# A change to a kernel

A Trainium2 kernel in raw Bass. Each change is traced through the code before it is run; then its result is given, and at the end why.

## The inputs

From the reference program:

~~~python
kernel_name = 'mk_xattn_ffn_d1_seqx_r8_46d9ff'
~~~

The reference program's inputs, by name, type and shape:

~~~text
x: float32 [64, 64, 128]
ctx_2048: float32 [64, 64, 256]
mask_BxS2_fk1: float32 [64, 64]
L0_xattn_W_src: float32 [256, 256]
L0_xattn_b_src: float32 [256]
L0_xattn_W_tgt: float32 [128, 128]
L0_xattn_b_tgt: float32 [128]
L0_xattn_W_out: float32 [128, 256]
L0_xattn_b_out: float32 [128]
L0_ffn_w_gate: float32 [352, 128]
L0_ffn_w_up: float32 [352, 128]
L0_ffn_w_down: float32 [128, 352]
~~~

## The kernel

This version passes the check below. Parts that the changes do not touch are left out, as marked.

~~~python
from contextlib import ExitStack
import concourse.bass as bass
from concourse import mybir
F32 = mybir.dt.float32
BF16 = mybir.dt.bfloat16
ALU = mybir.AluOpType
ACT = mybir.ActivationFunctionType
AX = mybir.AxisListType
P = 128
B, S, D = 64, 64, 128
C = 256
I = 352
H, HD = 8, 16
BLK = 16
TILES = 4
GT = TILES * P
NG = B * S // GT
NT = NG * TILES
PAIRS = H // 2
SUB = PAIRS - 1
IP = 384
NB_X, NB_H = D // BLK, I // BLK
WP = 88
WR = I // WP
WBLK = 2 * WR * NB_X
WALL = WBLK + IP // BLK
UNITS = NT // 2
LAST_U = UNITS - 1
D_BY_ACT = (NG - 3, NG - 2)
LAG = 7
EPS = 1e-5
BIG = 1e30
FLOOR = 1.0 + 2.0 ** -20
MAGIC = 2.0 ** 22
SIXTH_UP = (1.0 + 2.0 ** -22) / 6.0
SIX_DOWN = 6.0 * (1.0 - 2.0 ** -22)
PAD = 6e-12
TINY, TINY_UP = 1e-12, 1e-12 * (1.0 + 2.0 ** -22)
def on(g):
    return 0 <= g < NG
def evacuations():
    place = {}
    for m in range(NT + LAG + 1):
        if m % TILES == 1 and on(m // TILES + 1):
            place["x", m // TILES + 1] = len(place)
        if 0 <= m - LAG < NT:
            place["h", m - LAG] = len(place)
    return place
def xattn_ffn(nc, x, ctxT, mask_pairs, mask_rows, WsT, bkvq, WtT, WoT, bo, wg, wu, wd, out):
    with ExitStack() as ctx:
        def sb(name, shape, dt=F32):
            return ctx.enter_context(nc.sbuf_tensor(name, shape, dt))
        def sem(name):
            return ctx.enter_context(nc.semaphore(name))
# ... lines 55 to 110 left out
        a_pair = ctx.enter_context(nc.psum_tensor("a_pair", [P, 2, 512], F32))
        bank = {i: ctx.enter_context(nc.psum_tensor(f"bank{i}", [P, 512], F32)) for i in (0, 1, 4, 5, 6, 7)}
# ... lines 113 to 153 left out
        def tiles(g):
            return slice(g * TILES, (g + 1) * TILES)
        def past(eng, semaphore, value):
            if value > 0:
                eng.wait_ge(semaphore, value)
        def load_pairs(eng, p, t, loaded):
            eng.dma_start(mask_b[32 * p:32 * p + 2, t, :].rearrange("b n s -> b (n s)"),
                          mask_pairs[:, t.start * S:t.stop * S]).then_inc(loaded, 16)
# ... lines 162 to 164 left out
            def load_x(g):
                sp.dma_start(x_all[:, tiles(g), :], x_tiles[:, tiles(g), :]).then_inc(ld_x[g], 16)
            def load_c(g):
                past(sp, pe_v, g - 3)
                sp.dma_start(cT[g % 4][:, :, :], cT_halves[:, :, g * GT:(g + 1) * GT]).then_inc(ld_c[g], 16)
            def load_m(g):
                t = slice(g * GT, (g + 1) * GT)
                sp.dma_start(mask_bc[:, t], mask_rows[:, t].to_broadcast([P, GT])).then_inc(ld_m[g], 16)
            def store(g):
                sp.wait_ge(yo_ok[g], 1)
                sp.dma_start(out_tiles[:, tiles(g), :], y_out[g % 2][:, :, :]).then_inc(out_d[g % 2], 16)
            def store_last(part, t):
                sp.wait_ge(yo_ok[NG - 1], part)
                sp.dma_start(out_tiles[:, NT - TILES + t.start:NT - TILES + t.stop, :],
                             y_out[1][:, t, :]).then_inc(out_d[1], 16)
# ... lines 180 to 211 left out
        def _(pool):
            def rstd1_first():
                pool.wait_ge(aggr1, 1)
                nc.gpsimd.tensor_scalar(ve1[:, tiles(0)], mv1[:, tiles(0), 1], EPS, 1.0, ALU.add, ALU.mult).then_inc(var1, 1)
                pool.wait_ge(var1, 1)
                nc.gpsimd.tensor_tensor(rs1[:, tiles(0)], ve1[:, tiles(0)], minus_half[:, :], ALU.pow).then_inc(rstd1, 1)
            def rstd1_of(g):
                pool.wait_ge(aggr1, g + 1)
                nc.gpsimd.tensor_scalar(ve1[:, tiles(g)], mv1[:, tiles(g), 1], EPS, 1.0, ALU.add, ALU.mult).then_inc(var1, 1)
                nc.gpsimd.tensor_scalar(nm1[:, tiles(g)], mv1[:, tiles(g), 0], -1.0, 0.0, ALU.mult, ALU.add).then_inc(nm1_ok, 1)
                pool.wait_ge(var1, g + 1)
                nc.gpsimd.tensor_tensor(rs1[:, tiles(g)], ve1[:, tiles(g)], minus_half[:, :], ALU.pow).then_inc(rstd1, 1)
                pool.wait_ge(rstd1, g + 1)
                pool.wait_ge(nm1_ok, g)
                nc.gpsimd.tensor_tensor(nb1[:, tiles(g)], nm1[:, tiles(g)], rs1[:, tiles(g)], ALU.mult).then_inc(nb1_ok, 1)
            def rstd2_of(g):
                pool.wait_ge(aggr2, g + 1)
                nc.gpsimd.tensor_scalar(ve2[:, tiles(g)], mv2[:, tiles(g), 1], EPS, 1.0, ALU.add, ALU.mult).then_inc(var2, 1)
                nc.gpsimd.tensor_scalar(nm2[:, tiles(g)], mv2[:, tiles(g), 0], -1.0, 0.0, ALU.mult, ALU.add).then_inc(nm2_ok, 1)
                pool.wait_ge(var2, g + 1)
                nc.gpsimd.tensor_tensor(rs2[:, tiles(g)], ve2[:, tiles(g)], minus_half[:, :], ALU.pow).then_inc(rstd2, 1)
            def xn2_of(g):
                pool.wait_ge(rstd2, g + 1)
                pool.wait_ge(nm2_ok, g + 1)
                pool.wait_ge(x2_ok, g + 1)
                past(pool, am2_ok, g)
                past(pool, y2_ok, g)
                for j in range(TILES):
                    n = g * TILES + j
                    last = nc.gpsimd.tensor_scalar(xn2[:, j * NB_X:(j + 1) * NB_X, :].rearrange("p n k -> p (n k)"),
                                                   x_all[:, n, :], nm2[:, n:n + 1], rs2[:, n:n + 1], ALU.add, ALU.mult)
                last.then_inc(xn2_ok, 1)
            def scales2_of(g):
                pool.wait_ge(am2_ok, g + 1)
                past(pool, iv2_ok, g)
                nc.gpsimd.tensor_scalar(up2[:, :], am2[:, :], SIXTH_UP, TINY_UP, ALU.mult, ALU.max).then_inc(up2_ok, 1)
                past(pool, xq_ok, g)
                nc.gpsimd.tensor_scalar(sc2[:, :], am2[:, :], -1.0 / 6.0, -TINY, ALU.mult, ALU.min).then_inc(sc2_ok, 1)
            def weights_product(c):
                b = w_thirds[c]
                pool.wait_ge(wr_ok, c + 1)
                nc.gpsimd.tensor_tensor(w_all[:, b, :], wq_u[:, b, :],
                                        wq_nsc[:, b].unsqueeze(2).to_broadcast([P, b.stop - b.start, BLK]),
                                        ALU.mult).then_inc(wq_ok, 1)
            def add_bias(g):
                pool.wait_ge(bo_ok, 1)
                pool.wait_ge(xn_ok, g + 1)
                xs = x_all[:, tiles(g), :]
                nc.gpsimd.tensor_tensor(xs, xs, b_out[:, :, :].to_broadcast([P, TILES, D]), ALU.add).then_inc(xb_ok, 1)
            def expand_reciprocals(g):
                pool.wait_ge(rd_ok, g + 1)
                past(pool, pe_rd, g)
                nc.gpsimd.tensor_copy(rden_bc[:, :, :].rearrange("r j (h d) -> r (j h) d", d=HD),
                                      rden[:, :, :, :].rearrange("r j p e -> r (j p e)").unsqueeze(2).to_broadcast(
                                          [P, TILES * H, HD])).then_inc(rb_ok, 1)
            def y_of(g):
                pool.wait_ge(iv2_ok, g + 1)
                past(pool, r2_ok, g)
                nc.gpsimd.tensor_tensor(y2[:, :, :], xn2[:, :, :],
                                        iv2[:, :].unsqueeze(2).to_broadcast([P, TILES * NB_X, BLK]),
                                        ALU.mult).then_inc(y2_ok, 1)
            def xq_of(g):
                pool.wait_ge(r2_ok, g + 1)
                pool.wait_ge(sc2_ok, g + 1)
                nc.gpsimd.tensor_tensor(xq_all[:, tiles(g), :].rearrange("p t (n k) -> p (t n) k", k=BLK),
                                        r2[:, :, :],
                                        sc2[:, :].unsqueeze(2).to_broadcast([P, TILES * NB_X, BLK]),
                                        ALU.mult).then_inc(xq_ok, 1)
            nc.gpsimd.memset(ident[:, :], 0.0).then_inc(c_zero, 1)
            nc.gpsimd.memset(neg_ident[:, :], 0.0).then_inc(c_zero, 1)
            nc.gpsimd.memset(sel[:, :, :], 0.0).then_inc(c_zero, 1)
            nc.gpsimd.memset(minus_half[:, :], -0.5).then_inc(c_zero, 1)
            pool.wait_ge(c_zero, 4)
            nc.gpsimd.affine_select(out=ident[:, :], in_=ident[:, :], compare_op=ALU.not_equal, fill=1.0,
                                    base=0, pattern=[[-1, P]], channel_multiplier=1).then_inc(c_id, 1)
            nc.gpsimd.affine_select(out=neg_ident[:, :], in_=neg_ident[:, :], compare_op=ALU.not_equal, fill=-1.0,
                                    base=0, pattern=[[-1, P]], channel_multiplier=1).then_inc(c_id, 1)
            nc.gpsimd.affine_select(out=sel[0:2, :, :], in_=sel[0:2, :, :], compare_op=ALU.not_equal, fill=1.0,
                                    base=0, pattern=[[-1, 2], [0, S]], channel_multiplier=1).then_inc(c_id, 1)
            for s in range(2):
                nc.gpsimd.memset(val[s][:, :, :, :, :], 0.0).then_inc(v_zero, 1)
            rstd1_first()
            pool.wait_ge(ld_mb0, 16 * PAIRS)
            pool.wait_ge(mb_zero, 1)
            nc.gpsimd.tensor_scalar(neg_mask[:, tiles(0), :], mask_b[:, tiles(0), :], BIG, -BIG,
                                    ALU.mult, ALU.add).then_inc(nm_ok, 1)
            rstd1_of(1)
            pool.wait_ge(ld_mb, 16 * PAIRS)
            pool.wait_ge(mb_zero, 2)
            nc.gpsimd.tensor_scalar(neg_mask[:, TILES:, :], mask_b[:, TILES:, :], BIG, -BIG,
                                    ALU.mult, ALU.add).then_inc(nm_ok, 1)
            for i in range(2):
                nc.gpsimd.memset(hq[i][:, :, I:IP], 0.0).then_inc(hq_zero, 1)
                nc.gpsimd.memset(hh[i][:, :, BLK:BLK + 1], PAD).then_inc(pad_ok, 1)
            def attn_step(k):
                g1, g2, g4, g5 = k, k - 1, k - 3, k - 4
                if on(g4):
                    rstd2_of(g4)
                    xn2_of(g4)
                if on(g5):
                    xq_of(g5)
                if on(g4):
                    scales2_of(g4)
                if k == 1:
                    pool.wait_ge(wiv_ok, 1)
                    nc.gpsimd.tensor_tensor(wq_y[:, :, :], w_all[:, :, :],
                                            wq_iv[:, :].unsqueeze(2).to_broadcast([P, WALL, BLK]),
                                            ALU.mult).then_inc(wy_ok, 1)
                    rstd1_of(2)
                if on(g1) and g1 > 1:
                    add_bias(g1)
                if on(g4):
                    y_of(g4)
                if on(g2):
                    expand_reciprocals(g2)
                if k == 1:
                    add_bias(0)
                    add_bias(1)
                    rstd1_of(3)
                if 0 <= k - 4 < 3:
                    weights_product(k - 4)
                if on(g1 + 2) and k > 1:
                    rstd1_of(g1 + 2)
            for k in range(NG + 1):
                attn_step(k)
            rstd2_of(NG - 2)
            xn2_of(NG - 2)
            def y_unit(u):
                i = u % 2
                pool.wait_ge(ivh_ok, u + 1)
                pool.wait_ge(h_ok, 2 * u + 2)
                past(pool, rh_ok, u - 1)
                nc.gpsimd.tensor_tensor(yh[i][:, :, :], hh[i][:, :, 0:BLK],
                                        ivh[i][:, :].unsqueeze(2).to_broadcast([P, 2 * NB_H, BLK]),
                                        ALU.mult).then_inc(yh_ok, 1)
            def h_scales(u):
                pool.wait_ge(amh_ok, u + 1)
                past(pool, hq_ok, u - 3)
                nc.gpsimd.tensor_scalar(sch[u % 4][:, :], amh[u % 2][:, :], -1.0 / 6.0, -TINY,
                                        ALU.mult, ALU.min).then_inc(sch_ok, 1)
            def hq_unit(u):
                i = u % 2
                pool.wait_ge(rh_ok, u + 1)
                pool.wait_ge(sch_ok, u + 1)
                past(pool, pe_t, t_place["h", 2 * u - 3] + 1 if u >= 2 else 0)
                nc.gpsimd.tensor_tensor(hq[i][:, :, 0:I].rearrange("p t (n k) -> p t n k", k=BLK),
                                        rh[i][:, :, :].rearrange("p (t n) k -> p t n k", t=2),
                                        sch[u % 4][:, :].rearrange("p (t n) -> p t n", t=2).unsqueeze(3).to_broadcast(
                                            [P, 2, NB_H, BLK]),
                                        ALU.mult).then_inc(hq_ok, 1)
            def y_tile(t):
                pool.wait_ge(ivh_ok, UNITS)
                pool.wait_ge(h_ok, NT)
                pool.wait_ge(rh_ok, LAST_U - 1)
                b = slice(t * NB_H, (t + 1) * NB_H)
                nc.gpsimd.tensor_tensor(yh[1][:, b, :], hh[1][:, b, 0:BLK],
                                        ivh[1][:, b].unsqueeze(2).to_broadcast([P, NB_H, BLK]), ALU.mult).then_inc(yt_ok, 1)
            def hq_first_tile():
                pool.wait_ge(rt_ok, 1)
                pool.wait_ge(sch_ok, UNITS)
                pool.wait_ge(pe_t, t_place["h", NT - 5] + 1)
                nc.gpsimd.tensor_tensor(hq[1][:, 0, 0:I].rearrange("p (n k) -> p n k", k=BLK), rh[1][:, 0:NB_H, :],
                                        sch[LAST_U % 4][:, 0:NB_H].unsqueeze(2).to_broadcast([P, NB_H, BLK]),
                                        ALU.mult).then_inc(hqt_ok[0], 1)
            def residual_sum(g):
                pool.wait_ge(d_ok, D_BY_ACT.index(g) + 1)
                ys = y_out[g % 2][:, :, :]
                nc.gpsimd.tensor_tensor(ys, ys, x_all[:, tiles(g), :], ALU.add).then_inc(yo_ok[g], 1)
            for u in range(UNITS + 2):
                if 0 <= u - 2 < LAST_U:
                    hq_unit(u - 2)
                if u == 5:
                    xq_of(NG - 2)
                if u < UNITS:
                    h_scales(u)
                if u < LAST_U:
                    y_unit(u)
                if u == LAST_U:
                    y_tile(0)
                    y_tile(1)
                if u == UNITS + 1:
                    hq_first_tile()
                    residual_sum(D_BY_ACT[0])
                    residual_sum(D_BY_ACT[1])
                if u == 0:
                    xq_of(NG - 3)
                if u == 1:
                    scales2_of(NG - 2)
                if u == 2:
                    y_of(NG - 2)
                if u == 5:
                    rstd2_of(NG - 1)
                if u == 6:
                    xn2_of(NG - 1)
                if u == 7:
                    scales2_of(NG - 1)
                if u == 8:
                    y_of(NG - 1)
                if u == 10:
                    xq_of(NG - 1)
        @block.scalar
        def _(act):
            def normalise1(g):
                act.wait_ge(nb1_ok, g)
                act.wait_ge(ld_x[g], 16)
                past(act, pe_xnT, g - 1)
                for j in range(TILES):
                    n = g * TILES + j
                    last = nc.scalar.activation(xn[g % 2][:, j, :], x_all[:, n, :], ACT.Identity,
                                                bias=nb1[:, n:n + 1], scale=rs1[:, n:n + 1])
                last.then_inc(xn_ok, 1)
            def v_evac(g):
                s = g % 2
                act.wait_ge(pe_v, g + 1)
                past(act, pe_av, g - 1)
                act.wait_ge(v_zero, 2)
                vp = w0[:, :].rearrange("r (t p e d) -> r t p e d", t=TILES, p=PAIRS, e=2)
                for b in range(2):
                    for e in range(2):
                        last = nc.scalar.copy(val[s][64 * e:64 * e + 64, :, b, :, HD * e:HD * (e + 1)],
                                              vp[64 * b:64 * b + 64, :, :, e, :])
                last.then_inc(v_ok, 1)
            def av_evac(g):
                act.wait_ge(pe_av, g + 1)
                past(act, updT_ok, g)
                nc.scalar.copy(updU[:, :], (av_bank if g < NG - 1 else last_av)[:, :]).then_inc(av_ok, 1)
            def xnT_evac(g):
                act.wait_ge(pe_xnT, g + 1)
                past(act, pe_o, g - 2)
                nc.scalar.copy(xnT[g % 3][:, :], w0[:, :]).then_inc(xnT_ok, 1)
            def k_evac(g, e):
                act.wait_ge(pe_k, g + 1)
                past(act, pe_s, g - 1)
                act.wait_ge(c_bk, 1)
                evac = nc.scalar.activation(k_bd[g % 2][:, e, :], w1[:, :], ACT.Identity,
                                            bias=bk_of[:, e:e + 1], scale=head_of[:, e:e + 1])
                evac.then_inc(k_ok, 1)
            def exp(g, p):
                n = g * PAIRS + p
                pr = prob[g % 2][p][:, :, :].rearrange("p j c -> p (j c)")
                if p == SUB:
                    act.wait_ge(sub_ok, g + 1)
                    nc.scalar.activation(pr, pr, ACT.Exp, scale=float(HD) ** -0.5).then_inc(p_ok, 1)
                    return
                act.wait_ge(pe_mm, g * SUB + p + 1)
                past(act, pe_T, n + 1 - 2 * PAIRS)
                past(act, sum_ok, n + 1 - 2 * PAIRS)
                nc.scalar.activation(pr, s_bank[p][:, :], ACT.Exp, scale=float(HD) ** -0.5).then_inc(p_ok, 1)
            def probT_evac(g, p):
                act.wait_ge(pe_T, g * PAIRS + p + 1)
                past(act, pe_av, g)
                nc.scalar.copy(probT[p][:, :, :].rearrange("p j c -> p (j c)"), s_bank[p][:, :]).then_inc(pT_ok, 1)
            def y2_abs(g):
                act.wait_ge(y2_ok, g + 1)
                past(act, r2_ok, g)
                nc.scalar.activation(a2[:, :, :], y2[:, :, :], ACT.Abs, scale=MAGIC).then_inc(a2_ok, 1)
            def weight_evac(c):
                act.wait_ge(w_t, c + 1)
                if c < 2:
                    nc.scalar.copy(guT[:, c, :], av_bank[:, 0:I]).then_inc(w_sb, 1)
                else:
                    nc.scalar.copy(wdT[:, :, :].rearrange("p c n -> p (c n)"), av_bank[:, 0:IP]).then_inc(w_sb, 1)
            def x0_evac():
                act.wait_ge(pe_x0, 1)
                nc.scalar.copy(xqT[0][:, :], w1[:, :]).then_inc(x0_ok, 1)
            def silu(n):
                act.wait_ge(pe_g, n + 1)
                past(act, h_ok, n - 1)
                nc.scalar.activation(sg[n % 2][:, :], gu_bank[2 * n % 3][:, 0:I], ACT.Silu).then_inc(sg_ok, 1)
            act.dma_start(b_kvq[:, :], bkvq).then_inc(ld_b, 16)
            act.dma_start(wsT[:, :, :], WsT.rearrange("(c p) o -> p c o", p=P)).then_inc(ld_ws, 16)
            act.wait_ge(mb_zero, 1)
            for p in range(PAIRS // 2, PAIRS):
                load_pairs(act, p, slice(0, TILES), ld_mb0)
            act.dma_start(wtT[:, :], WtT).then_inc(ld_wt, 16)
            act.wait_ge(c_zero, 4)
            nc.scalar.activation(warm[:, :], minus_half[:, :], ACT.Exp)
            act.wait_ge(mb_zero, 2)
            for p in range(PAIRS):
                load_pairs(act, p, slice(TILES, NT), ld_mb)
            def attn_step(k):
                g1, g2, g3, g4 = k, k - 1, k - 2, k - 3
                if on(g1) and k > 1:
                    normalise1(g1)
                if 0 <= k - 6 < 3:
                    weight_evac(k - 6)
                if on(g2):
                    v_evac(g2)
                if k == 0:
                    xnT_evac(0)
                    k_evac(0, 0)
                    k_evac(0, 1)
                    normalise1(1)
                if on(g3):
                    av_evac(g3)
                if on(g1) and k > 0:
                    xnT_evac(g1)
                    if k == 2:
                        act.wait_ge(wy_ok, 1)
                        for b in w_thirds:
                            nc.scalar.activation(wq_a[:, b, :], wq_y[:, b, :], ACT.Abs, scale=MAGIC).then_inc(wa_ok, 1)
                    k_evac(g1, 0)
                if k == NG:
                    x0_evac()
                if on(g2):
                    exp(g2, 0)
                    exp(g2, 1)
                    exp(g2, 2)
                    if k < NG:
                        probT_evac(g2, 0)
                    exp(g2, 3)
                    if k == NG:
                        probT_evac(g2, 0)
                        nc.scalar.activation(warm[:, :], minus_half[:, :], ACT.Silu)
                    probT_evac(g2, 1)
                    probT_evac(g2, 2)
                if on(g1) and k > 0:
                    k_evac(g1, 1)
                if on(g2):
                    probT_evac(g2, 3)
                if on(g4) and g4 < NG - 3:
                    y2_abs(g4)
            for k in range(NG + 1):
                attn_step(k)
            def h_abs(u):
                act.wait_ge(yh_ok, u + 1)
                past(act, rh_ok, u)
                nc.scalar.activation(ah, yh[u % 2][:, :, :].rearrange("p (t n) k -> p t (n k)", t=2), ACT.Abs,
                                     scale=MAGIC).then_inc(ah_ok, 1)
            def xqT_evac(g):
                place = t_place["x", g]
                act.wait_ge(pe_t, place + 1)
                past(act, pe_u, (g - 1) * TILES)
                nc.scalar.copy(xqT[g % 2][:, :], t_bank[place % 2][:, :]).then_inc(t_ok, 1)
            def hT_evac(n):
                place = t_place["h", n]
                act.wait_ge(pe_t, place + 1)
                past(act, pe_dn, n - 1)
                nc.scalar.copy(hT[n % 2][:, :, :].rearrange("p c t -> p (c t)"),
                               t_bank[place % 2][:, 0:IP]).then_inc(t_ok, 1)
            def h_inverse(u):
                act.wait_ge(ivr_ok, u + 1)
                past(act, yh_ok, u - 1)
                nc.scalar.activation(ivh[u % 2][:, :], ivr[u % 2][:, :], ACT.Copy, scale=SIX_DOWN).then_inc(ivh_ok, 1)
            def abs_tile(t):
                act.wait_ge(yt_ok, t + 1)
                act.wait_ge(h_ok, NT)
                nc.scalar.activation(at_bank[t][:, 0:I], yh[1][:, t * NB_H:(t + 1) * NB_H, :].rearrange("p n k -> p (n k)"),
                                     ACT.Abs, scale=MAGIC).then_inc(at_ok, 1)
            def down_evac(g):
                act.wait_ge(pe_dn, (g + 1) * TILES)
                past(act, out_d[g % 2], 16 * (g // 2))
                nc.scalar.copy(y_out[g % 2][:, :, :].rearrange("p t d -> p (t d)"), d_bank[:, :]).then_inc(d_ok, 1)
            for m in range(NT + LAG + 1):
                if m >= NT and (m - LAG - 1) % TILES == 0 and (m - LAG - 1) // TILES - 1 in D_BY_ACT:
                    down_evac((m - LAG - 1) // TILES - 1)
                if m < NT:
                    silu(m)
                if m % 2 == 0 and 0 < m < NT:
                    h_inverse(m // 2 - 1)
                if m == 0:
                    y2_abs(NG - 3)
                    av_evac(NG - 1)
                if m % TILES == 1 and on(m // TILES + 1):
                    xqT_evac(m // TILES + 1)
                if m == 8:
# ... lines 578 to 582 left out
                if m == NT:
                    h_inverse(LAST_U)
                if m % 2 and 0 <= (m - 3) // 2 < LAST_U:
                    h_abs((m - 3) // 2)
                if m == 2 * LAST_U + 3:
# ... lines 588 to 590 left out
        def _(dve):
# ... lines 592 to 595 left out
            def stats(g, st, mv, st_ok, ag_ok):
                for j in range(TILES):
                    n = g * TILES + j
                    last = nc.vector.bn_stats(st[:, n, :], x_all[:, n, :])
                last.then_inc(st_ok, 1)
                dve.wait_ge(st_ok, g + 1)
                for j in range(TILES):
                    n = g * TILES + j
                    last = nc.vector.bn_aggr(mv[:, n, :], st[:, n, :])
                last.then_inc(ag_ok, 1)
            def stats1(g):
                dve.wait_ge(ld_x[g], 16)
                stats(g, st1, mv1, stat1, aggr1)
            def normalise_first():
                dve.wait_ge(rstd1, 1)
                dve.wait_ge(aggr1, 1)
                for j in range(TILES):
                    last = nc.vector.tensor_scalar(xn[0][:, j, :], x_all[:, j, :], mv1[:, j, 0:1], rs1[:, j:j + 1],
                                                   ALU.subtract, ALU.mult)
                last.then_inc(xn_ok, 1)
            def stats2(g):
                dve.wait_ge(x2_ok, g + 1)
                stats(g, st2, mv2, stat2, aggr2)
            def q_masked(g):
                dve.wait_ge(pe_q, g + 1)
                dve.wait_ge(ld_m[g], 16)
                if g == 0:
                    dve.wait_ge(ld_b, 16)
                past(dve, pe_s, g - 1)
                nc.vector.scalar_tensor_tensor(out=q_m[g % 2][:, :], in0=w0[:, :], scalar=b_q,
                                               in1=mask_bc[:, g * GT:(g + 1) * GT],
                                               op0=ALU.add, op1=ALU.mult).then_inc(qm_ok, 1)
            def row_max(g, p):
                n = g * PAIRS + p
                dve.wait_ge(pe_s, g + 1)
                past(dve, *((sub_ok, g) if p == SUB else (pe_mm, (g - 1) * SUB + p + 1)))
                nc.vector.tensor_reduce(mx[p][:, :, :].rearrange("r j e -> r (j e)"),
                                        s_bank[p][:, :].rearrange("r (h s) -> r h s", s=S),
                                        AX.X, ALU.max).then_inc(mx_ok, 1)
            def minus_max(g):
                n = g * PAIRS + SUB
                dve.wait_ge(mx_ok, n + 1)
                past(dve, pe_T, n + 1 - 2 * PAIRS)
                past(dve, sum_ok, n + 1 - 2 * PAIRS)
                nc.vector.tensor_tensor(prob[g % 2][SUB][:, :, :].rearrange("r j (e s) -> r (j e) s", s=S),
                                        s_bank[SUB][:, :].rearrange("r (h s) -> r h s", s=S),
                                        mx[SUB][:, :, :].rearrange("r j e -> r (j e)").unsqueeze(2).to_broadcast(
                                            [P, 2 * TILES, S]),
                                        ALU.subtract).then_inc(sub_ok, 1)
            def row_sum(g, p):
                dve.wait_ge(p_ok, g * PAIRS + p + 1)
                past(dve, rd_ok, g)
                nc.vector.tensor_reduce(den[:, :, p, :], prob[g % 2][p][:, :, :].rearrange("r j (e s) -> r j e s", e=2),
                                        AX.X, ALU.add).then_inc(sum_ok, 1)
            def reciprocals(g):
                dve.wait_ge(sum_ok, (g + 1) * PAIRS)
                past(dve, rb_ok, g)
                nc.vector.reciprocal(rden[:, :, :, :], den[:, :, :, :]).then_inc(rd_ok, 1)
            def update(g):
                dve.wait_ge(av_ok, g + 1)
                dve.wait_ge(pe_rd, g + 1)
                past(dve, pe_o, g)
                nc.vector.tensor_tensor(updT[:, :], o_bank[:, :], updU[:, :], ALU.mult).then_inc(updT_ok, 1)
            def x2_add(g):
                dve.wait_ge(pe_o, g + 1)
                dve.wait_ge(xb_ok, g + 1)
                xs = x_all[:, tiles(g), :]
                nc.vector.tensor_tensor(xs, o_bank[:, :].rearrange("p (t d) -> p t d", t=TILES), xs, ALU.add).then_inc(x2_ok, 1)
            def block_max(g):
                dve.wait_ge(xn2_ok, g + 1)
                past(dve, up2_ok, g)
                past(dve, sc2_ok, g)
                nc.vector.tensor_reduce(am2[:, :], xn2[:, :, :], AX.X, ALU.max,
                                        apply_absolute_value=True).then_inc(am2_ok, 1)
            def block_reciprocal(g):
                dve.wait_ge(up2_ok, g + 1)
                past(dve, y2_ok, g)
                nc.vector.reciprocal(iv2[:, :], up2[:, :]).then_inc(iv2_ok, 1)
            def s3_round(g):
                dve.wait_ge(a2_ok, g + 1)
                dve.wait_ge(y2_ok, g + 1)
                nc.vector.scalar_tensor_tensor(out=u2[:, :, :], in0=a2[:, :, :], scalar=FLOOR * MAGIC, in1=y2[:, :, :],
                                               op0=ALU.max, op1=ALU.add).then_inc(u2_ok, 1)
                dve.wait_ge(u2_ok, g + 1)
                past(dve, xq_ok, g)
                nc.vector.scalar_tensor_tensor(out=r2[:, :, :], in0=a2[:, :, :], scalar=FLOOR * MAGIC, in1=u2[:, :, :],
                                               op0=ALU.max, op1=ALU.subtract).then_inc(r2_ok, 1)
            def weights_scales():
                dve.wait_ge(ld_fw, 16 * 3)
                dve.wait_ge(w_zero, 2)
                nc.vector.tensor_reduce(wq_am[:, :], w_all[:, :, :], AX.X, ALU.max,
                                        apply_absolute_value=True).then_inc(wam_ok, 1)
                dve.wait_ge(wam_ok, 1)
                nc.vector.tensor_scalar(wq_up[:, :], wq_am[:, :], SIXTH_UP, TINY_UP, ALU.mult, ALU.max).then_inc(wup_ok, 1)
                nc.vector.tensor_scalar(wq_nsc[:, :], wq_am[:, :], -1.0 / 6.0, -TINY, ALU.mult, ALU.min).then_inc(wam_ok, 1)
                dve.wait_ge(wup_ok, 1)
                nc.vector.reciprocal(wq_iv[:, :], wq_up[:, :]).then_inc(wiv_ok, 1)
            def weights_round_up(c):
                b = w_thirds[c]
                dve.wait_ge(wy_ok, 1)
                dve.wait_ge(wa_ok, c + 1)
                nc.vector.scalar_tensor_tensor(out=wq_u[:, b, :], in0=wq_a[:, b, :], scalar=FLOOR * MAGIC,
                                               in1=wq_y[:, b, :], op0=ALU.max, op1=ALU.add).then_inc(wu_ok, 1)
            def weights_round_down(c):
                b = w_thirds[c]
                dve.wait_ge(wu_ok, c + 1)
                nc.vector.scalar_tensor_tensor(out=wq_u[:, b, :], in0=wq_a[:, b, :], scalar=FLOOR * MAGIC,
                                               in1=wq_u[:, b, :], op0=ALU.max, op1=ALU.subtract).then_inc(wr_ok, 1)
            dve.wait_ge(c_id, 3)
            for p in range(1, PAIRS):
                nc.vector.tensor_copy(sel[32 * p:32 * p + 2, :, :], sel[0:2, :, :]).then_inc(c_sel, 1)
            nc.vector.tensor_reduce(head_of[:, :], ident[:, :].rearrange("r (q e d) -> r e q d", e=2, d=HD),
                                    AX.XY, ALU.add).then_inc(c_head, 1)
            stats1(0)
            normalise_first()
            dve.wait_ge(c_head, 1)
            dve.wait_ge(ld_b, 16)
            nc.vector.tensor_scalar(bk_of[:, :], head_of[:, :], b_k, None, ALU.mult).then_inc(c_bk, 1)
            stats1(1)
            def attn_step(k):
                g1, g2, g3, g4 = k, k - 1, k - 2, k - 3
                if on(g4):
                    x2_add(g4)
                    stats2(g4)
                if on(g2):
                    for p in range(PAIRS):
                        row_max(g2, p)
                if on(g3):
                    update(g3)
                if on(g2):
                    minus_max(g2)
                if on(g4):
                    block_max(g4)
                if k == 1:
                    weights_scales()
                if k == 2:
                    weights_round_up(0)
                if on(g1):
                    q_masked(g1)
                if k == 1:
                    stats1(2)
                if on(g2):
                    for p in range(PAIRS):
                        row_sum(g2, p)
                        if p == 0 and on(g4):
                            block_reciprocal(g4)
                    reciprocals(g2)
                elif on(g4):
                    block_reciprocal(g4)
                if k == 1:
                    dve.wait_ge(bo_pe, 1)
                    dve.wait_ge(ld_o, 32)
                    nc.vector.tensor_tensor(b_out[:, 0, :], o_bank[:, 0:D], b_out[:, 0, :], ALU.add).then_inc(bo_ok, 1)
                    stats1(3)
                if on(g1 + 2) and k > 1:
                    stats1(g1 + 2)
                if k == 2:
                    weights_round_up(1)
                if k == 3:
                    weights_round_down(0)
                if k == 5:
                    weights_round_down(1)
                if k == 6:
                    weights_round_up(2)
                    weights_round_down(2)
                if k == NG:
                    x2_add(NG - 2)
                    stats2(NG - 2)
                if on(g4) and g4 < NG - 3:
                    s3_round(g4)
            for k in range(NG + 1):
                attn_step(k)
            def h_product(n):
                u, t = n // 2, n % 2
                dve.wait_ge(sg_ok, n + 1)
                dve.wait_ge(pe_u, n + 1)
                past(dve, yh_ok, u - 1)
                nc.vector.tensor_tensor(hh[u % 2][:, t * NB_H:(t + 1) * NB_H, 0:BLK],
                                        gu_bank[(2 * n + 1) % 3][:, 0:I].rearrange("p (n k) -> p n k", k=BLK),
                                        sg[n % 2][:, :].rearrange("p (n k) -> p n k", k=BLK), ALU.mult).then_inc(h_ok, 1)
            def h_max(u):
                dve.wait_ge(h_ok, 2 * u + 2)
                dve.wait_ge(pad_ok, 2)
                past(dve, sch_ok, u - 1)
                nc.vector.tensor_reduce(amh[u % 2][:, :], hh[u % 2][:, :, :], AX.X, ALU.max,
                                        apply_absolute_value=True).then_inc(amh_ok, 1)
            def h_reciprocal(u):
                dve.wait_ge(amh_ok, u + 1)
                past(dve, ivh_ok, u - 1)
                nc.vector.reciprocal(ivr[u % 2][:, :], amh[u % 2][:, :]).then_inc(ivr_ok, 1)
            def h_round(u):
                i = u % 2
                dve.wait_ge(ah_ok, u + 1)
                dve.wait_ge(yh_ok, u + 1)
                past(dve, rh_ok, u)
                nc.vector.scalar_tensor_tensor(out=uh, in0=ah, scalar=FLOOR * MAGIC,
                                               in1=yh[i][:, :, :].rearrange("p (t n) k -> p t (n k)", t=2),
                                               op0=ALU.max, op1=ALU.add).then_inc(uh_ok, 1)
                dve.wait_ge(uh_ok, u + 1)
                past(dve, hq_ok, u - 1)
                nc.vector.scalar_tensor_tensor(out=rh[i][:, :, :].rearrange("p (t n) k -> p t (n k)", t=2), in0=ah,
                                               scalar=FLOOR * MAGIC, in1=uh,
                                               op0=ALU.max, op1=ALU.subtract).then_inc(rh_ok, 1)
            def residual(g):
                dve.wait_ge(pe_dn, (g + 1) * TILES)
                past(dve, out_d[g % 2], 16 * (g // 2))
                nc.vector.tensor_tensor(y_out[g % 2][:, :, :], d_bank[:, :].rearrange("p (t d) -> p t d", t=TILES),
                                        x_all[:, tiles(g), :], ALU.add).then_inc(yo_ok[g], 1)
            def residual_last(t):
                dve.wait_ge(pe_dn, NT - TILES + t.stop)
                dve.wait_ge(out_d[1], 16 * (NG // 2 - 1))
                nc.vector.tensor_tensor(y_out[1][:, t, :],
                                        last_d[t.start][:, t.start * D:t.stop * D].rearrange("p (t d) -> p t d", d=D),
                                        x_all[:, NT - TILES + t.start:NT - TILES + t.stop, :],
                                        ALU.add).then_inc(yo_ok[NG - 1], 1)
            def round_tile(t):
                b = slice(t * NB_H, (t + 1) * NB_H)
                dve.wait_ge(at_ok, t + 1)
                dve.wait_ge(yt_ok, t + 1)
                dve.wait_ge(rh_ok, LAST_U)
                nc.vector.scalar_tensor_tensor(out=uh[:, t, :], in0=at_bank[t][:, 0:I], scalar=FLOOR * MAGIC,
                                               in1=yh[1][:, b, :].rearrange("p n k -> p (n k)"),
                                               op0=ALU.max, op1=ALU.add).then_inc(ut_ok, 1)
                dve.wait_ge(ut_ok, t + 1)
                dve.wait_ge(hq_ok, LAST_U - 1)
                nc.vector.scalar_tensor_tensor(out=rh[1][:, b, :].rearrange("p n k -> p (n k)"), in0=at_bank[t][:, 0:I],
                                               scalar=FLOOR * MAGIC, in1=uh[:, t, :],
                                               op0=ALU.max, op1=ALU.subtract).then_inc(rt_ok, 1)
            def hq_last_tile():
                dve.wait_ge(rt_ok, 2)
                dve.wait_ge(sch_ok, UNITS)
                dve.wait_ge(pe_t, t_place["h", NT - 5] + 1)
                nc.vector.tensor_tensor(hq[1][:, 1, 0:I].rearrange("p (n k) -> p n k", k=BLK), rh[1][:, NB_H:, :],
                                        sch[LAST_U % 4][:, NB_H:].unsqueeze(2).to_broadcast([P, NB_H, BLK]),
                                        ALU.mult).then_inc(hqt_ok[1], 1)
            for m in range(NT + LAG + 2):
                if m < NT:
                    h_product(m)
                if (m - LAG) % TILES == 0 and 0 <= (m - LAG) // TILES - 1 < D_BY_ACT[0]:
                    residual((m - LAG) // TILES - 1)
                if m == 0:
                    s3_round(NG - 3)
                if m % 2 == 0 and 0 <= m // 2 - 2 < LAST_U:
                    h_round(m // 2 - 2)
                if m == 2 * LAST_U + 4:
                    round_tile(0)
                    round_tile(1)
                    hq_last_tile()
                if m % 2 and m < NT:
                    h_max(m // 2)
                    h_reciprocal(m // 2)
                if m == 0:
                    update(NG - 1)
                if m == 4:
                    x2_add(NG - 1)
                    block_max(NG - 2)
                if m == 6:
                    block_reciprocal(NG - 2)
                if m == 9:
                    s3_round(NG - 2)
                if m == 11:
                    stats2(NG - 1)
                if m == 15:
                    block_max(NG - 1)
                if m == 17:
                    block_reciprocal(NG - 1)
                if m == 20:
                    s3_round(NG - 1)
            residual_last(slice(0, TILES - 1))
            residual_last(slice(TILES - 1, TILES))
        @block.tensor
        def _(pe):
            def bias_of_values():
                pe.wait_ge(ld_o, 32)
                pe.wait_ge(ld_b, 16)
                nc.tensor.matmul(o_bank[:, 0:D], b_v.to_broadcast([P, P]), woT[:, 1, :],
                                 start=True, stop=True).then_inc(bo_pe, 1)
            def scores(g):
                s = g % 2
                pe.wait_ge(qm_ok, g + 1)
                pe.wait_ge(k_ok, 2 * g + 2)
                pe.wait_ge(nm_ok, 1 if g == 0 else 2)
                pe.wait_ge(c_sel, PAIRS - 1)
                past(pe, pT_ok, g * PAIRS)
                for p in range(PAIRS):
                    r = slice(32 * p, 32 * p + 2)
                    nc.tensor.matmul(s_bank[p][:, :], sel[r, :, :].rearrange("r b s -> r (b s)"),
                                     neg_mask[r, tiles(g), :].unsqueeze(2).to_broadcast([2, TILES, 2, S]),
                                     start=True, stop=False, skip_group_check=True)
                for j in range(TILES):
                    for b in range(2):
                        t = slice(j * P + b * S, j * P + (b + 1) * S)
                        for p in range(PAIRS):
                            r = slice(32 * p, 32 * p + 32)
                            last = nc.tensor.matmul(s_bank[p][64 * b:64 * b + 64, j * P:(j + 1) * P],
                                                    q_m[s][r, t], k_bd[s][r, :, t],
                                                    start=False, stop=True, skip_group_check=True)
                last.then_inc(pe_s, 1)
            def minus_max(g, p):
                pe.wait_ge(mx_ok, g * PAIRS + p + 1)
                nc.tensor.matmul(s_bank[p][:, :], neg_ident[:, :],
                                 mx[p][:, :, :].rearrange("r j e -> r (j e)").unsqueeze(2).to_broadcast([P, 2 * TILES, S]),
                                 start=False, stop=True, skip_group_check=True).then_inc(pe_mm, 1)
            def prob_transpose(g, p):
                pe.wait_ge(p_ok, g * PAIRS + p + 1)
                for j in range(TILES):
                    last = nc.tensor.transpose(s_bank[p][:, j * P:(j + 1) * P], prob[g % 2][p][:, j, :], ident[:, :])
                last.then_inc(pe_T, 1)
            def attend(g):
                pe.wait_ge(pT_ok, (g + 1) * PAIRS)
                pe.wait_ge(v_ok, g + 1)
                past(pe, av_ok, g)
                past(pe, w_sb, min(g - 3, 3))
                bank = av_bank if g < NG - 1 else last_av
                for j in range(TILES):
                    for b in range(2):
                        for p in range(PAIRS):
                            last = nc.tensor.matmul(bank[32 * p:32 * p + 32, j * P + b * S:j * P + (b + 1) * S],
                                                    val[g % 2][:, j, b, p, :], probT[p][:, j, b * S:(b + 1) * S],
                                                    start=True, stop=True)
                last.then_inc(pe_av, 1)
            def spread_reciprocals(g):
                pe.wait_ge(rb_ok, g + 1)
                past(pe, x2_ok, g)
                pe.wait_ge(bo_ok, 1)
                for j in range(TILES):
                    last = nc.tensor.transpose(o_bank[:, j * P:(j + 1) * P], rden_bc[:, j, :], ident[:, :])
                last.then_inc(pe_rd, 1)
            def xn_transpose(g):
                pe.wait_ge(xn_ok, g + 1)
                past(pe, v_ok, g)
                for j in range(TILES):
                    last = nc.tensor.transpose(w0[:, j * P:(j + 1) * P], xn[g % 2][:, j, :], ident[:, :])
                last.then_inc(pe_xnT, 1)
            def k_project(g):
                pe.wait_ge(ld_ws, 16)
                pe.wait_ge(ld_c[g], 16)
                past(pe, k_ok, 2 * g)
                for c in range(2):
                    last = nc.tensor.matmul(w1[:, :], wsT[:, c, 0:D], cT[g % 4][:, c, :], start=(c == 0), stop=(c == 1))
                last.then_inc(pe_k, 1)
            def q_project(g):
                pe.wait_ge(ld_wt, 16)
                pe.wait_ge(xnT_ok, g + 1)
                nc.tensor.matmul(w0[:, :], wtT[:, :], xnT[g % 3][:, :], start=True, stop=True).then_inc(pe_q, 1)
            def v_project(g, half):
                pe.wait_ge(qm_ok, g + 1)
                for j in (2 * half, 2 * half + 1):
                    for c in range(2):
                        last = nc.tensor.matmul(w0[:, j * P:(j + 1) * P], cT[g % 4][:, c, j * P:(j + 1) * P],
                                                wsT[:, c, D:2 * D], start=(c == 0), stop=(c == 1))
                if half:
                    last.then_inc(pe_v, 1)
            def out_project(g):
                pe.wait_ge(updT_ok, g + 1)
                for j in range(TILES):
                    t = slice(j * P, (j + 1) * P)
                    nc.tensor.matmul(o_bank[:, t], xnT[g % 3][:, t], woT[:, 0, :], start=True, stop=False)
                    last = nc.tensor.matmul(o_bank[:, t], updT[:, t], woT[:, 1, :], start=False, stop=True)
                last.then_inc(pe_o, 1)
# ... lines 956 to 969 left out
            def x0_transpose():
                pe.wait_ge(xq_ok, 1)
                pe.wait_ge(k_ok, 2 * NG)
                for j in range(TILES):
                    last = nc.tensor.transpose(w1[:, j * P:(j + 1) * P], xq_all[:, j, :], ident[:, :])
                last.then_inc(pe_x0, 1)
            def xq_transpose(g):
                place = t_place["x", g]
                pe.wait_ge(xq_ok, g + 1)
                pe.wait_ge(pT_ok, NT)
                past(pe, t_ok, place - 1)
                for j in range(TILES):
                    last = nc.tensor.transpose(t_bank[place % 2][:, j * P:(j + 1) * P], xq_all[:, g * TILES + j, :], ident[:, :])
                last.then_inc(pe_t, 1)
# ... lines 984 to 998 left out
                nc.tensor.matmul(gu_bank[(2 * n + 1) % 3][:, 0:I], xqT[g % 2][:, t], guT[:, 1, :],
                                 start=True, stop=True).then_inc(pe_u, 1)
            def h_transpose(n):
                place, u = t_place["h", n], n // 2
                if u < LAST_U:
                    pe.wait_ge(hq_ok, u + 1)
                else:
                    pe.wait_ge(hqt_ok[n % 2], 1)
                pe.wait_ge(hq_zero, 2)
                past(pe, t_ok, place - 1)
                for c in range(3):
                    last = nc.tensor.transpose(t_bank[place % 2][:, c * P:(c + 1) * P],
                                               hq[u % 2][:, n % 2, c * P:(c + 1) * P], ident[:, :])
                last.then_inc(pe_t, 1)
            def down(n):
                g, j = n // TILES, n % TILES
                pe.wait_ge(t_ok, t_place["h", n] + 1)
                bank = d_bank if g < NG - 1 else last_d[j]
                if n == NT - 1:
                    pe.wait_ge(rh_ok, LAST_U)
                if j == 0:
                    if g == NG - 1:
                        pe.wait_ge(h_ok, NT)
                    elif g - 1 in D_BY_ACT:
                        pe.wait_ge(d_ok, 1)
                    elif g > 0:
                        pe.wait_ge(yo_ok[g - 1], 1)
                    pe.wait_ge(x2_ok, NG)
                    pe.wait_ge(w_sb, 3)
                for c in range(3):
                    last = nc.tensor.matmul(bank[:, j * P:(j + 1) * P], hT[n % 2][:, c, :], wdT[:, c, :],
                                            start=(c == 0), stop=(c == 2))
                last.then_inc(pe_dn, 1)
            def warm_up(count):
                for _ in range(count):
                    nc.tensor.matmul(av_bank[:, 0:P], neg_ident[:, :], neg_ident[:, :], start=True, stop=True)
            pe.wait_ge(c_id, 3)
            warm_up(34)
            def attn_step(k):
                g1, g2, g3 = k, k - 1, k - 2
                if on(g2):
                    scores(g2)
                if k == 1:
                    v_project(0, 0)
                    v_project(0, 1)
                    k_project(1)
                if on(g3):
                    attend(g3)
                    spread_reciprocals(g3)
                if k == 0:
                    k_project(0)
                    warm_up(8)
                    xn_transpose(0)
                    warm_up(8)
                    q_project(0)
                    warm_up(10)
                elif on(g1):
                    xn_transpose(g1)
                    if k > 1:
                        k_project(g1)
                if k == NG:
                    x0_transpose()
                if on(g2):
                    minus_max(g2, 0)
                    minus_max(g2, 1)
                if on(g1) and k > 0:
                    q_project(g1)
                if on(g2):
                    minus_max(g2, 2)
                    prob_transpose(g2, 0)
                    prob_transpose(g2, 1)
                if on(g1) and k > 0:
                    v_project(g1, 0)
                if on(g2):
                    prob_transpose(g2, 2)
                if k == 1:
                    prob_transpose(0, 3)
                if on(g1) and k > 0:
                    v_project(g1, 1)
                if k == 1:
                    bias_of_values()
                elif on(g2):
                    prob_transpose(g2, 3)
                if on(g3):
                    out_project(g3)
                if 0 <= k - 5 < 3:
                    weight_transpose(k - 5)
            for k in range(NG + 1):
                attn_step(k)
            gate_up(0)
            attend(NG - 1)
            for m in range(NT + LAG + 1):
                if 1 <= m < NT:
                    gate_up(m)
                if m == 1:
                    spread_reciprocals(NG - 1)
                if m == 3:
                    out_project(NG - 1)
                if m % TILES == 1 and on(m // TILES + 1):
                    xq_transpose(m // TILES + 1)
                if 0 <= m - LAG < NT:
                    h_transpose(m - LAG)
                if 0 <= m - LAG - 1:
                    down(m - LAG - 1)
def kernel(x, ctx_2048, mask_BxS2_fk1, L0_xattn_W_src, L0_xattn_b_src, L0_xattn_W_tgt, L0_xattn_b_tgt,
           L0_xattn_W_out, L0_xattn_b_out, L0_ffn_w_gate, L0_ffn_w_up, L0_ffn_w_down):
    import numpy as np
    import concourse.bacc as bacc
    from concourse.bass_utils import run_bass_kernel_spmd
    lay = np.ascontiguousarray
    ws = np.asarray(L0_xattn_W_src).T
    mask = np.asarray(mask_BxS2_fk1)
    arrays = {
        "x": lay(np.asarray(x).reshape(B * S, D)),
        "ctxT": lay(np.asarray(ctx_2048).reshape(B * S, C).T),
        "mask_pairs": lay(mask.reshape(NT, 2, S).transpose(1, 0, 2).reshape(2, NT * S)),
        "mask_rows": lay(mask.reshape(1, B * S)),
        "WsT": lay(ws),
        "bkvq": lay(np.concatenate([np.asarray(L0_xattn_b_src), np.asarray(L0_xattn_b_tgt)]).reshape(3, D).T),
        "WtT": lay(np.asarray(L0_xattn_W_tgt).T),
        "WoT": lay(np.asarray(L0_xattn_W_out).T),
        "bo": lay(np.asarray(L0_xattn_b_out).reshape(1, D)),
        "wg": lay(np.asarray(L0_ffn_w_gate)),
        "wu": lay(np.asarray(L0_ffn_w_up)),
        "wd": lay(np.asarray(L0_ffn_w_down)),
    }
    nc = bacc.Bacc("TRN2", target_bir_lowering=False, num_devices=1)
    args = [nc.dram_tensor(f"in_{n}", a.shape, mybir.dt.from_np(a.dtype), kind="ExternalInput").ap()
            for n, a in arrays.items()]
    out = nc.dram_tensor("out_y", (B * S, D), F32, kind="ExternalOutput").ap()
    xattn_ffn(nc, *args, out)
    r = run_bass_kernel_spmd(nc, [{f"in_{n}": a for n, a in arrays.items()}], core_ids=[0])
    return r.results[0]["out_y"].reshape(B, S, D)
~~~

## The check

Each version is built for the chip and then run in the instruction-level simulator with its race detector on. The run must end, and the outputs must be finite and agree with the reference within bounds. A version can fail by a data race, a semaphore race, a deadlock, NaN or inf, wrong values, a read of memory that it has not written, or a refusal by the build. The simulator fills memory that was never written with NaN and refuses most reads of bytes that still belong to an earlier tile.

## Change 1, to the kernel above

~~~diff
--- before.py
+++ after.py
@@ -328,10 +328,10 @@
                     add_bias(0)
                     add_bias(1)
                     rstd1_of(3)
+                if on(g1 + 2) and k > 1:
+                    rstd1_of(g1 + 2)
                 if 0 <= k - 4 < 3:
                     weights_product(k - 4)
-                if on(g1 + 2) and k > 1:
-                    rstd1_of(g1 + 2)
             for k in range(NG + 1):
                 attn_step(k)
             rstd2_of(NG - 2)
@@ -449,7 +449,7 @@
             def exp(g, p):
                 n = g * PAIRS + p
                 pr = prob[g % 2][p][:, :, :].rearrange("p j c -> p (j c)")
-                if p == SUB:
+                if p == SUB and g < NG - 1:
                     act.wait_ge(sub_ok, g + 1)
                     nc.scalar.activation(pr, pr, ACT.Exp, scale=float(HD) ** -0.5).then_inc(p_ok, 1)
                     return
@@ -722,7 +722,7 @@
                         row_max(g2, p)
                 if on(g3):
                     update(g3)
-                if on(g2):
+                if on(g2) and k < NG:
                     minus_max(g2)
                 if on(g4):
                     block_max(g4)
@@ -846,7 +846,7 @@
                     h_reciprocal(m // 2)
                 if m == 0:
                     update(NG - 1)
-                if m == 4:
+                if m == 5:
                     x2_add(NG - 1)
                     block_max(NG - 2)
                 if m == 6:
@@ -1065,6 +1065,8 @@
                     q_project(g1)
                 if on(g2):
                     minus_max(g2, 2)
+                if k == NG:
+                    minus_max(g2, SUB)
                     prob_transpose(g2, 0)
                     prob_transpose(g2, 1)
                 if on(g1) and k > 0:
~~~

### Trace

1. Hunks in order.
 - Pool `attn_step`: `rstd1_of(g1 + 2)` moves before `weights_product(k - 4)`; semaphores `aggr1`, `var1`, `nm1_ok`, `rstd1`, `nb1_ok`, `wr_ok`, `wq_ok`.
 - ACT `exp`: the special branch becomes `p == SUB and g < NG - 1`, so g=7, p=3 reads `s_bank[3]` after a `pe_mm` wait.
 - DVE `attn_step`: `minus_max(g2)` is skipped at k = NG; `sub_ok` ends at 7.
 - DVE tail: `x2_add(NG - 1)` and `block_max(NG - 2)` move from m=4 to m=5.
 - PE `attn_step`: `if k == NG:` with `minus_max(g2, SUB)` is inserted after `minus_max(g2, 2)`; the two following context lines, `prob_transpose(g2, 0)` and `prob_transpose(g2, 1)`, keep their deeper indent. Semaphores `pe_mm`, `pe_T`.

2. Constants: GT = 512, NG = 4096/512 = 8, NT = 32, PAIRS = 4, SUB = 3.

3. Pool hunk. Does the swap close a cycle? Both calls run only at k=4 and 5. At k=4, `rstd1_of(6)` waits `aggr1` >= 7, raised by DVE `stats1(6)` in its step 4; `weights_product(0)` waits `wr_ok` >= 1 from DVE step 3. At k=5, `weights_round_down(1)` follows `stats1(7)` on DVE anyway. Neither DVE call waits for `wq_ok`. Closed by the program order of the DVE lines.

4. `exp(7, 3)`. The wait is `pe_mm` >= 7*3+3+1 = 25. PE raises it 3 times a group, 24 in all, plus one for `minus_max(7, SUB)` = 25. That matmul waits `mx_ok` >= 32, given by `row_max(7, 3)`, which itself waits `sub_ok` >= 7, still reached by groups 0 to 6. `past(act, pe_T, 24)` asks for the `pe_T` count of groups 0 to 5 at four each; whether four each still occur is taken up in step 6.

5. DVE tail. At m=5 the order is `h_product(5)`, `h_max(2)`, `h_reciprocal(2)`, `x2_add(7)`, `block_max(6)`. `h_max(2)` needs `sch_ok` >= 1, `h_product(5)` needs `yh_ok` >= 1, and `h_reciprocal(2)` needs `ivh_ok` >= 1. Pool gives the first two at u=0, before `scales2_of(6)` at u=1, and ACT gives the third at m=2. `block_reciprocal(6)` stays later, at m=6. No wait points back; gate_up is partly left out and is not relied on.

6. PE hunk. Who issues `prob_transpose(g, 0)` and `(g, 1)` for g = 0 to 6? After the change the only calls with p = 0 or 1 sit under `if k == NG:`, that is k=8, g2=7. For k=1 to 7 only p=2 and p=3 remain, so `pe_T` rises 2 per group instead of 4.

7. First trip, k=1, g2=0, on PE: `scores(0)`, `v_project(0, *)`, `k_project(1)`, `xn_transpose(1)`, `minus_max` 0 and 1, `q_project(1)`, `minus_max` 2, `v_project(1, 0)`, `prob_transpose(0, 2)` (`pe_T` = 1), `prob_transpose(0, 3)` (`pe_T` = 2), `v_project(1, 1)`, `bias_of_values`. Then k=2 opens with `scores(1)`.

8. ACT at k=1: `v_evac(0)`, `xnT_evac(1)`, `k_evac(1, 0)` (`k_ok` = 3), `exp` 0, 1, 2 (`p_ok` = 3). `probT_evac(0, 0)` waits `pe_T` >= 1, met by the transpose of pair 2; it copies untransposed scores from `s_bank[0]`. `exp(0, 3)` gives `p_ok` = 4. `probT_evac(0, 1)` waits `pe_T` >= 2 and passes. `probT_evac(0, 2)` waits `pe_T` >= 3.

9. Can a third increment come? PE stands at `scores(1)`, which waits `k_ok` >= 4 and `pT_ok` >= 4. `k_ok` 4 comes from `k_evac(1, 1)`, placed after `probT_evac(0, 2)` on ACT; `pT_ok` stands at 2. The next `prob_transpose` is behind `scores(1)`. The two queues hold each other. The left-out weight_transpose is first called at k=5, behind this point.

10. Does a race come before the stop? The early read of `s_bank[0]` follows PE's completed `minus_max(0, 0)` through `pe_mm`, and PE writes only banks of pairs 2 and 3 afterwards; the same holds for pair 1. The Trainium skill states that MATMULs complete in program order, so the `pe_T` value of 1 also covers the earlier writes to `s_bank[0]`. The bytes are finite, and `attend(0)` never consumes them. `pe_T` has PE alone as its incrementer.

11. Weighing: the wrong contents of `probT[0]` and `probT[1]` never reach the output, since the cycle between `probT_evac(0, 2)` and `scores(1)` closes on every schedule in the second attention step. The other hunks close. The forecast is a deadlock.

Verdict before the run: it deadlocks (chance of passing: 2 in 100).

### Result

The version deadlocked.

~~~text
DeadlockException: Deadlock detected!
simulate(): machine quiescent with 7 timeline(s) still parked — deadlock:
  Core 0: PE waits for ACT, ACT waits for PE.
  Core 0: PE is stuck at I-2549 (EventSemaphore, just before kernel.py:882): k_ok (Sem174) is 3 and must be >= 4. ACT I-679 (Activation, kernel.py:446) would add 1, but comes 2 instructions after I-676, where ACT is stuck; 12 more instructions would add to it.
  Core 0: ACT is stuck at I-676 (TensorCopy, kernel.py:463): pe_T (Sem169) is 2 and must be >= 3. PE I-2656 (Matmult, kernel.py:902) would add 1, but comes 96 instructions after I-2549, where PE is stuck; 15 more instructions would add to it.
  Core 0: DVE is stuck at I-1483 (EventSemaphore, just before kernel.py:632): pe_s (Sem167) is 1 and must be >= 2. PE I-2586 (Matmult, kernel.py:890) would add 1, but comes 37 instructions after I-2549, where PE is stuck; 6 more instructions would add to it.
  Core 0: SP is stuck at I-85 (DMACopy, kernel.py:169): pe_v (Sem166) is 2 and must be >= 3. PE I-2661 (Matmult, kernel.py:945) would add 1, but comes 100 instructions after I-2549, where PE is stuck; 5 more instructions would add to it.
  Core 0: PL is stuck at I-177 (TensorTensor, kernel.py:260): xn_ok (Sem161) is 2 and must be >= 3. ACT I-688 (Activation, kernel.py:420) would add 1, but comes 8 instructions after I-676, where ACT is stuck; 5 more instructions would add to it.
~~~

## Trying a fix

Steps 6 to 9 found this: `pe_T` is 2 where ACT's `probT_evac(0, 2)` needs 3, and `k_ok` is 3 where PE's `scores(1)` needs 4. The transposes of pairs 0 and 1 must run whenever `on(g2)`, with only the extra product under `k == NG`.

~~~diff
--- before.py
+++ after.py
@@ -1068,4 +1068,5 @@
                 if k == NG:
                     minus_max(g2, SUB)
+                if on(g2):
                     prob_transpose(g2, 0)
                     prob_transpose(g2, 1)
~~~

Each group again raises `pe_T` four times, so `probT_evac` reads transposed pairs and `k_evac(1, 1)` is reached. At k = 8 the product of pair 3 waits for `mx_ok` 32 and lifts `pe_mm` to 25, which `exp(7, 3)` needs; `pe_T` reaches 24 by k = 7. The other hunks add no cycle in the printed code. The remaining risk is a left-out wait, such as one on `sub_ok` or one in `gate_up`, that the first stop hid. Chance of passing: 90 in 100.

The patched version passed the check.

The run confirms that the patched version ends with right values, all five hunks together; no hunk was tested alone, and the patched version was not run on a chip. The patch cures the fault and gives up no part of the change. The guarded `minus_max(g2, SUB)` could instead follow `prob_transpose(g2, 1)`: those transposes wait only for `exp(7, 0)` and `exp(7, 1)`, which ACT runs before `exp(7, 3)` (not run). No left-out wait stopped the run.

## Why change 1 failed

The rule is in the code: each queue runs in order, and each wait needs its full count. Before the change both transposes stood under `if on(g2):`, so every group brought its four increments before PE came to the next `scores`. A chip would hang too, since the Trainium skill's page on debugging hangs lists unsatisfiable semaphore waits as a cause (not run).

The trace in hindsight. The forecast was right. Step 6 decided it by asking which block now owns the two transposes, and steps 7 to 9 followed the counts to the stop. Step 10 is false in "PE writes only banks of pairs 2 and 3 afterwards": after `minus_max(0, 0)` PE also writes `s_bank[1]` in `minus_max(0, 1)` and `w0` in `q_project(1)`. None of these writes touches `s_bank[0]`, and none after `minus_max(0, 1)` touches `s_bank[1]`, so its conclusion that no race comes before the stop is unaffected. The doubts of steps 3 to 5 are settled for the simulator by the patched version, which keeps the Pool swap, the changed `exp`, the skipped DVE call and the move to m = 5. Step 5 set the partly left-out gate_up aside, and step 9 needed only the printed call of weight_transpose.

To carry over. When a new `if` is inserted above already indented lines, check which block owns the lines below it, then recount per step the semaphore increments they carry against the waits of the other engine.
